# A change to a kernel

A Trainium2 kernel in raw Bass. Each change is traced through the code before it is run; then its result is given, and at the end why.

## The inputs

From the reference program:

~~~python
kernel_name = 'mk_seq_preln_d4_jaxref_r8_5b3041'
~~~

The reference program's inputs, by name, type and shape:

~~~text
L0_attn_x: float32 [4, 256, 512]
L0_attn_Wq: float32 [4096, 512]
L0_attn_Wk: float32 [1024, 512]
L0_attn_Wv: float32 [1024, 512]
L0_attn_Wo: float32 [512, 4096]
L0_ffn_router_w: float32 [4, 512]
L0_ffn_A: float32 [4, 16, 512]
L0_ffn_B: float32 [4, 512, 16]
L1_attn_wq: float32 [512, 512]
L1_attn_wk: float32 [512, 128]
L1_attn_wv: float32 [512, 128]
L1_attn_wo: float32 [512, 512]
L1_ffn_weight: float32 [512, 512]
L1_ffn_lora_A: float32 [8, 512, 16]
L1_ffn_lora_B: float32 [8, 16, 512]
L1_ffn_gw1: float32 [32, 512]
L1_ffn_gb1: float32 [32]
L1_ffn_ln_gamma: float32 [32]
L1_ffn_ln_beta: float32 [32]
L1_ffn_gw2: float32 [8, 32]
L1_ffn_gb2: float32 [8]
L2_attn_wq: float32 [512, 512]
L2_attn_wk: float32 [128, 512]
L2_attn_wv: float32 [128, 512]
L2_attn_wo: float32 [512, 512]
L2_ffn_w1: float32 [1376, 512]
L2_ffn_w3: float32 [1376, 512]
L2_ffn_w2: float32 [512, 1376]
L2_ffn_lora_A1: float32 [16, 512]
L2_ffn_lora_B1: float32 [1376, 16]
L2_ffn_lora_A3: float32 [16, 512]
L2_ffn_lora_B3: float32 [1376, 16]
L2_ffn_lora_A2: float32 [16, 1376]
L2_ffn_lora_B2: float32 [512, 16]
L3_attn_Wq: float32 [512, 512]
L3_attn_bq: float32 [512]
L3_attn_Wk: float32 [256, 512]
L3_attn_bk: float32 [256]
L3_attn_Wv: float32 [256, 512]
L3_attn_bv: float32 [256]
L3_ffn_gate_w: float32 [512, 8]
L3_ffn_up_w: float32 [512, 1024]
L3_ffn_down_w: float32 [1024, 512]
L3_ffn_fc1_w: float32 [512, 256]
L3_ffn_fc2_w: float32 [256, 512]
L3_ffn_expert_w: float32 [256, 256]
L3_ffn_ln_gamma: float32 [512]
L3_ffn_ln_beta: float32 [512]
~~~

## The kernel

This version passes the check below. Parts that the changes do not touch are left out, as marked.

~~~python
from contextlib import ExitStack
import concourse.bass as bass
from concourse import mybir
F32 = mybir.dt.float32
BF16 = mybir.dt.bfloat16
F32R = mybir.dt.float32r
ALU = mybir.AluOpType
ACT = mybir.ActivationFunctionType
AX = mybir.AxisListType
BATCH, SEQ, DIM = 4, 256, 512
P = 128
KC = DIM // P
QT = SEQ // P
TILES = BATCH * QT
# ... lines 15 to 20 left out
HEADS, HD = 32, 16
# ... lines 22 to 26 left out
E0, RANK = 4, 16
E1 = 8
# ... lines 29 to 34 left out
class Chain:
    def __init__(self, eng, sem, per_turn, before=0):
        self.eng, self.sem, self.per, self.before, self.k = eng, sem, per_turn, before, 0
    def start(self, turn):
        self.turn, self.k = turn, 0
    def link(self, ins):
        self.k += 1
        ins.then_inc(self.sem, 1)
        self.eng.wait_ge(self.sem, self.turn * self.per + (self.before + self.k))
    def end(self):
        assert self.k == self.per, (self.k, self.per)
def four_layers(nc, dram, out):
    with ExitStack() as stack:
        def sem(name):
            return stack.enter_context(nc.semaphore(name))
        def keep(name, shape, dtype=F32):
# ... lines 51 to 54 left out
        ident = keep("ident", [P, P])
# ... lines 56 to 63 left out
        top = [base]
        where = {}
        def place(name, shape, dtype=F32, at=None):
            size = 1
            for s in shape[1:]:
                size *= s
            size = (size * (2 if dtype == BF16 else 4) + 63) // 64 * 64
            if at is None:
                at = top[0]
                top[0] += size
            where[name] = at
            return nc.alloc_sbuf_tensor_at(name, shape, dtype, offset=at), at + size
        ps = stack.enter_context(nc.psum_tensor("ps", [P, 8, 512], F32))
# ... lines 77 to 79 left out
        normed = sem("normed")
        rstd_ready = sem("rstd_ready")
        var_ready = sem("var_ready")
        pool_norm_chain = sem("pool_norm_chain")
        flipped = sem("flipped")
        xT_ready = sem("xT_ready")
        residual = sem("residual")
        def updates(sub, b=0):
            return (G0 + sub - 1) * TILES + b * QT
        half_ready = sem("half_ready")
        def norm_stats(dve, sub, b):
            if sub == 0:
                dve.wait_ge(x_in[b], 16 * QT)
            else:
                dve.wait_ge(residual, updates(sub))
            for i in range(QT):
                nc.vector.bn_stats(stats[:, i, :], x[:, bass.ds(b * QT + i, 1), :].rearrange("p a d -> p (a d)"))
            dve.drain()
            for i in range(QT):
                nc.vector.bn_aggr(mean_var[:, i, :], stats[:, i, :]).then_inc(var_ready, 1)
        def norm_apply(dve, sub, b, xn):
            turn = sub * BATCH + b
            for i in range(QT):
                tile = x[:, bass.ds(b * QT + i, 1), :].rearrange("p a d -> p (a d)")
                dve.wait_ge(rstd_ready, turn * QT + (i + 1))
                nc.vector.tensor_scalar(xn[:, i, :], tile, mean_var[:, i, 0:1], rstd[:, i, :],
                                        ALU.subtract, ALU.mult).then_inc(normed, 1)
        def norm_vector(dve, sub, b, xn):
            norm_stats(dve, sub, b)
            norm_apply(dve, sub, b, xn)
# ... lines 110 to 116 left out
        def norm_tensor(pe, sub, b, xn, bank=0, step=1):
            turn = sub * BATCH + b
            for i in range(QT):
                pe.wait_ge(normed, turn * QT + (i + 1))
                for k in range(KC):
                    last = nc.tensor.transpose(ps[:, bank + i * step, k * P:(k + 1) * P], xn[:, i, k * P:(k + 1) * P], ident[:, :])
                last.then_inc(flipped, 1)
        def norm_scalar(act, sub, b, xT, bank=0, step=1):
            turn = sub * BATCH + b
            for i in range(QT):
                act.wait_ge(flipped, turn * QT + (i + 1))
                nc.scalar.activation(xT[:, :, i * P:(i + 1) * P], ps[:, bank + i * step, :].rearrange("p (k t) -> p k t", k=KC),
                                     ACT.Copy).then_inc(xT_ready, 1)
# ... lines 130 to 135 left out
        def split_xT(dve, sub, b, hi, lo, bank, ready, step=1):
# ... lines 137 to 141 left out
        def layer0_attention():
# ... lines 143 to 170 left out
            xn, end = place("l0_xn", [P, QT, DIM])
# ... lines 172 to 240 left out
                    load_groups(sp, "f0")
# ... lines 242 to 259 left out
                    def turn_of(p, more):
                        for n in range(HEADS0):
                            if n + 1 < HEADS0:
                                if (n + 1) % R0 == 0:
                                    add_rope(p, place_of(n + 1) - 1)
                                add_rope(p, place_of(n + 1))
                            s = n % 2
                            pool.wait_ge(sum_inverted, p * HEADS0 + (n + 1))
                            nc.gpsimd.tensor_tensor(prob[:, s, 0:P], prob[:, s, 0:P],
                                                    rowsum[:, s, 0:1].to_broadcast([P, P]), ALU.mult)
                            nc.gpsimd.tensor_tensor(prob[:, s, P:3 * P], prob[:, s, P:3 * P],
                                                    rowsum[:, s, 1:2].to_broadcast([P, 2 * P]), ALU.mult).then_inc(scaled, 1)
                        if more:
                            add_rope(p + 1, 0)
                            add_rope(p + 1, 1)
# ... lines 275 to 515 left out
        top[0] = LAYER0_END
        l0_ar, _ = place("l0_ar", [P, KC, E0 * RANK + E0])
        l0_b, _ = place("l0_b", [P, DIM])
        lower4, _ = place("lower4", [P, E0 * E0])
        top[0] = base
        l1_qkv, _ = place("l1_qkv", [P, KC, DIM + 2 * KV_HEADS[0] * HD])
        l1_wo, _ = place("l1_wo", [P, KC, DIM])
        l1_w, _ = place("l1_w", [P, KC, DIM])
        l1_ag, _ = place("l1_ag", [P, KC, E1 * RANK + 4 * E1])
        l1_b, _ = place("l1_b", [P, DIM])
        l1_gvec, _ = place("l1_gvec", [P, 3 * 4 * E1 + E1])
        l1_gw2, _ = place("l1_gw2", [4 * E1, E1])
        top[0] = base
        l2_w13, _ = place("l2_w13", [P, KC, 2 * HID2])
        l2_w2, _ = place("l2_w2", [P, HC2, DIM])
        l2_a13, _ = place("l2_a13", [P, KC, 96])
        l2_b13, _ = place("l2_b13", [96, HID2])
        l2_a2, _ = place("l2_a2", [P, HC2, RANK])
        l2_b2, _ = place("l2_b2", [96, DIM])
        after = top[0]
        top[0] = base
        l3_up, _ = place("l3_up", [P, KC, INT3])
        l3_down, _ = place("l3_down", [P, IC3, DIM])
        l3_fc1, _ = place("l3_fc1", [P, KC, LAT3 + E3])
        l3_expert, _ = place("l3_expert", [P, LC3, LAT3])
        l3_fc2, _ = place("l3_fc2", [P, LC3, DIM])
        l3_gb, behind3 = place("l3_gb", [P, 2 * DIM])
        top[0] = after
        l2_qkv, _ = place("l2_qkv", [P, KC, DIM + 2 * KV_HEADS[1] * HD])
        l2_wo, _ = place("l2_wo", [P, KC, DIM])
        rope, _ = place("rope", [P, QT, 2, HD])
        lower8, _ = place("lower8", [P, E1 * E1])
        work = top[0]
        l3_qkv, top[0] = place("l3_qkv", [P, KC, DIM + 2 * KV_HEADS[2] * HD], at=after)
        l3_bias, top[0] = place("l3_bias", [P, DIM + 2 * KV_HEADS[2] * HD], at=top[0])
# ... lines 551 to 575 left out
        def await_group(eng, group):
            eng.wait_ge(arrived[group], 16 * len(arriving[group]))
        top[0] = work
        xn, _ = place("xn", [P, QT, DIM])
        xT, _ = place("xT", [P, KC, SEQ])
        attn, _ = place("attn", [P, QT, DIM], at=where["xn"])
        aT, _ = place("aT", [P, KC, SEQ])
        oT, _ = place("oT", [P, UNITS, SEQ])
        SHIFT = STACK
        qsT, _ = place("qsT", [P, HEADS, SEQ], BF16)
        ksT, _ = place("ksT", [P, 16, SEQ], BF16)
        val, _ = place("val", [P, QT, 16, VPAD])
        vf, _ = place("vf", [P, QT, 256])
        negmaxT, _ = place("negmaxT", [96, SEQ], BF16)
        negmax, _ = place("negmax", [P, QT, 3, HEADS], BF16)
        rowmax, _ = place("rowmax", [P, QT, HEADS])
        maxrest, _ = place("maxrest", [P, QT, HEADS])
        rowrcp, _ = place("rowrcp", [P, QT, HEADS])
        qs, _ = place("qs", [P, QT, HEADS, STACK], BF16)
        ks, _ = place("ks", [P, QT, 16, STACK], BF16)
        probT, _ = place("probT", [P, 4, 3 * SEQ])
        qf, _ = place("qf", [P, QT, DIM])
        kf, _ = place("kf", [P, QT, 256])
        rot, _ = place("rot", [P, DIM + 256])
        rest, _ = place("rest", [P, DIM + 256])
# ... lines 601 to 629 left out
        def attention(a, sub, wqkv, wo, weights, bias, early_loads):
# ... lines 631 to 639 left out
            with nc.Block() as block:
# ... lines 641 to 648 left out
                def _(pool):
# ... lines 650 to 655 left out
                    def front(b):
                        norm_gpsimd(pool, sub, b)
                        turn = b + t0
                        for i in range(QT):
                            if rotary:
                                pool.wait_ge(rope_muled, turn * QT + (i + 1))
                                nc.gpsimd.tensor_tensor(qf[:, i, :], qf[:, i, :], rot[:, 0:DIM], ALU.add)
                                nc.gpsimd.tensor_tensor(kf[:, i, 0:kvd], kf[:, i, 0:kvd], rot[:, DIM:DIM + kvd],
                                                        ALU.add).then_inc(qk_float, 1)
# ... lines 665 to 669 left out
                            nc.gpsimd.tensor_tensor(restk, kf[:, i, 0:kvd].rearrange("p (h d) -> p h d", d=HD),
                                                    ks[:, i, 0:kv, HD:2 * HD], ALU.subtract).then_inc(rest_ready, 1)
                            pool.wait_ge(part_cut, turn * 6 + (3 * i + 2))
                            nc.gpsimd.tensor_tensor(restq, restq, qs[:, i, :, 3 * HD:4 * HD], ALU.subtract)
                            nc.gpsimd.tensor_tensor(restk, restk, ks[:, i, 0:kv, 2 * HD:3 * HD],
                                                    ALU.subtract).then_inc(rest_ready, 1)
# ... lines 676 to 679 left out
                def _(dve):
                    def front_rope(b, i):
# ... lines 682 to 699 left out
                        else:
                            nc.vector.tensor_tensor(qf[:, i, :], pq, l3_bias[:, 0:DIM], ALU.add)
                            nc.vector.tensor_tensor(vf[:, i, 0:kvd], ps[:, 7, kvd:2 * kvd], l3_bias[:, DIM + kvd:DIM + 2 * kvd],
                                                    ALU.add).then_inc(v_staged, 1)
                            nc.vector.tensor_tensor(kf[:, i, 0:kvd], pk, l3_bias[:, DIM:DIM + kvd], ALU.add).then_inc(qk_float, 1)
# ... lines 705 to 711 left out
                    def row_maxima(b, i, before=False):
                        turn = b + t0
                        for hg in range(UNITS):
# ... lines 715 to 720 left out
                            nc.vector.reduce_max(out_, s[:, :, :, 0:(i + 1) * P], AX.X).then_inc(maxed, 1)
                        dve.wait_ge(maxed, turn * (2 * UNITS) + (i + 1) * UNITS)
                        nc.vector.tensor_scalar(negmax[:, i, 0, :], rowmax[:, i, :], -1.0, None, ALU.mult).then_inc(max_chain, 1)
                        dve.wait_ge(max_chain, turn * (3 * QT) + (3 * i + 1))
                        nc.vector.scalar_tensor_tensor(maxrest[:, i, :], rowmax[:, i, :], -1.0, negmax[:, i, 0, :],
                                                       ALU.mult, ALU.subtract).then_inc(max_chain, 1)
# ... lines 727 to 729 left out
                        nc.vector.tensor_tensor(negmax[:, i, 2, :], maxrest[:, i, :], negmax[:, i, 1, :],
                                                ALU.subtract).then_inc(negmax_ready, 1)
# ... lines 732 to 734 left out
                    def divide(b, c):
                        turn = b + t0
                        half, i = c // 2, c % 2
# ... lines 738 to 740 left out
                        nc.vector.reciprocal(rcp, o[:, :, HD]).then_inc(rcp_chain, 1)
# ... lines 742 to 745 left out
                    def add_output(b, i):
                        turn = b + t0
                        tile = x[:, bass.ds(b * QT + i, 1), :].rearrange("p a d -> p (a d)")
                        if rotary:
                            dve.wait_ge(out_done, turn * QT + (i + 1))
                            nc.vector.tensor_tensor(tile, ps[:, 4 + i, :], tile, ALU.add).then_inc(residual, 1)
                        else:
                            dve.wait_ge(attn_ready, turn * 4 + 4)
                            view = tile.rearrange("p (g k d) -> p k g d", g=rep, d=HD)
                            nc.vector.tensor_tensor(view, view, attn[:, i, :].rearrange("p (k g d) -> p k g d", g=rep, d=HD),
                                                    ALU.add).then_inc(residual, 1)
# ... lines 757 to 784 left out
                    await_group(dve, "a1" if rotary else bias)
# ... lines 786 to 801 left out
                def _(act):
                    def stage_values(b, i):
                        if rotary:
                            act.wait_ge(rope_muled, (b + t0) * QT + (i + 1))
                            nc.scalar.activation(vf[:, i, 0:kvd], ps[:, 7, kvd:2 * kvd], ACT.Copy).then_inc(v_staged, 1)
                    def cut(b, i, part, pieces=(0, 1)):
# ... lines 808 to 821 left out
                        half = HEADS // 2
# ... lines 823 to 825 left out
                        if 1 in pieces:
                            nc.scalar.activation(k4[:, :, rows_k, :], k3.to_broadcast([P, kv, n, HD]), ACT.Copy).then_inc(part_cut, 1)
# ... lines 828 to 834 left out
                    def keep_values(b, last_turn):
# ... lines 836 to 838 left out
                        nc.scalar.activation(val[:, :, 0:kv, 0:HD], vf[:, :, 0:kvd].rearrange("p i (h d) -> p i h d", d=HD),
                                             ACT.Copy).then_inc(val_ready, 1)
                    def exps(b, e):
# ... lines 842 to 846 left out
                        nc.scalar.activation(probT[:, e % 4, :], ps[:, bank:bank + 2, :].rearrange("p a t -> p (a t)")[:, 0:3 * SEQ],
                                             ACT.Exp, scale=SCALES[a]).then_inc(exped, 1)
# ... lines 849 to 851 left out
                    def back(b, more):
# ... lines 853 to 871 left out
                        if rotary:
                            for i in range(QT):
                                act.wait_ge(attn_flipped, turn * QT + (i + 1))
                                nc.scalar.activation(aT[:, :, i * P:(i + 1) * P], ps[:, 6 + i, :].rearrange("p (k t) -> p k t", k=KC),
                                                     ACT.Copy).then_inc(aT_ready, 1)
# ... lines 877 to 887 left out
                def _(pe):
# ... lines 889 to 959 left out
                    def flip_output(b, c):
                        half, i = c // 2, c % 2
                        pe.wait_ge(oT_ready, (b + t0) * UNITS + 4 * (half + 1))
# ... lines 963 to 973 left out
                    def back(b, more, before):
                        turn = b + t0
                        for hg in range(UNITS):
                            score(b, 0, hg)
                            if hg == 1 and more:
                                if before:
                                    pe.wait_ge(aT_ready, turn * QT)
                                norm_tensor(pe, sub, b + 1, xn, 6)
                            if hg % 2 and before:
                                output_piece(b - 1, 0, hg // 2)
                        for hg in range(UNITS):
# ... lines 985 to 987 left out
                            if hg == 5:
                                if before:
                                    pe.wait_ge(residual, updates(sub, b - 1) + 1)
# ... lines 991 to 993 left out
                        if before:
                            pe.wait_ge(residual, updates(sub, b - 1) + 2)
# ... lines 996 to 1022 left out
                        if rotary:
                            for i in range(QT):
                                pe.wait_ge(attn_ready, turn * 4 + (3 + i))
                                for k in range(KC):
                                    last = nc.tensor.transpose(ps[:, 6 + i, k * P:(k + 1) * P], attn[:, i, k * P:(k + 1) * P], ident[:, :])
# ... lines 1028 to 1031 left out
                    await_group(pe, weights)
                    pe.wait_ge(val_set, 3 * a + 3)
                    norm_tensor(pe, sub, 0, xn, 6)
                    for i in range(QT):
                        project_q(0, i)
                        project_kv(0, i)
                    flip_stack(0, range(2 * SU))
                    pe.wait_ge(stackT_vector, su0 + SU)
                    pe.wait_ge(stackT_scalar, su0 + SU)
                    back(0, True, False)
                    with pe.Fori(1, BATCH - 1) as b:
                        back(b, True, rotary)
                    back(BATCH - 1, False, rotary)
                    if rotary:
                        for i in range(QT):
                            for k in range(KC):
                                output_piece(BATCH - 1, i, k)
        top[0] = work + QT * DIM * 4 + KC * SEQ * 4
        logits, _ = place("logits", [P, QT, E1])
# ... lines 1051 to 1063 stand in the diff
        topg, _ = place("topg", [P, TILES, 2])
        weighed, _ = place("weighed", [P, TILES, 2, E1])
        wexp, _ = place("wexp", [P, TILES, E1])
        counts, _ = place("counts", [P, 2 * E1])
        ones, _ = place("ones", [P, P])
        hid, _ = place("hid", [P, QT, 4 * E1])
        hidT, _ = place("hidT", [4 * E1, SEQ])
        hstats, _ = place("hstats", [P, QT, 6])
        hmv, _ = place("hmv", [P, QT, 2])
        hrstd, _ = place("hrstd", [P, QT, 1])
        gap, _ = place("gap", [P, QT, 2])
        parts = after + (DIM + 2 * KV_HEADS[2] * HD) * KC * 4
        top[0] = parts
        w13_hi, _ = place("w13_hi", [P, KC, 2 * HID2], F32R)
        w2_hi, _ = place("w2_hi", [P, HC2, DIM], F32R)
        a13_hi, _ = place("a13_hi", [P, KC, 96], F32R)
        a2_hi, _ = place("a2_hi", [P, HC2, RANK], F32R)
        b13_parts, _ = place("b13_parts", [96, HID2], F32R)
        w13_lo, w2_lo, a13_lo, a2_lo = (place(f"{n}_lo", shape, F32R, at=at)[0] for n, shape, at in (
            ("w13", [P, KC, 2 * HID2], where["l2_w13"]), ("w2", [P, HC2, DIM], where["l2_w2"]),
            ("a13", [P, KC, 96], where["l2_a13"]), ("a2", [P, HC2, RANK], where["l2_a2"])))
        xn2, _ = place("xn2", [P, QT, DIM])
        xT2_hi, _ = place("xT2_hi", [P, KC, SEQ], F32R)
        xT2_lo, _ = place("xT2_lo", [P, KC, SEQ], F32R)
        lowT, _ = place("lowT", [96, 2, SEQ], F32R)
        low2T, _ = place("low2T", [96, SEQ])
        lmask, _ = place("lmask", [96, 2])
        tanh_, _ = place("tanh_", [P, 2, SEQ])
        gate_, _ = place("gate_", [P, 2, SEQ])
        g_hi, _ = place("g_hi", [P, 4, SEQ], F32R)
        g_lo, _ = place("g_lo", [P, 4, SEQ], F32R)
        top[0] = behind3
        up_hi, _ = place("up_hi", [P, KC, INT3], F32R)
        down_hi, _ = place("down_hi", [P, IC3, DIM], F32R)
        fc1_hi, _ = place("fc1_hi", [P, KC, LAT3 + E3], F32R)
        expert_hi, _ = place("expert_hi", [P, LC3, LAT3], F32R)
        fc2_hi, _ = place("fc2_hi", [P, LC3, DIM], F32R)
        up_lo, down_lo, fc1_lo, expert_lo, fc2_lo = (place(f"{n}_lo", shape, F32R, at=at)[0] for n, shape, at in (
# ... lines 1102 to 1104 left out
        xn3, _ = place("xn3", [P, QT, DIM])
        xT3_hi, _ = place("xT3_hi", [P, KC, SEQ], F32R)
        xT3_lo, _ = place("xT3_lo", [P, KC, SEQ], F32R)
        lat_hi, _ = place("lat_hi", [P, LC3, SEQ], F32R)
        lat_lo, _ = place("lat_lo", [P, LC3, SEQ], F32R)
        exp_hi, _ = place("exp_hi", [P, LC3, SEQ], F32R)
        exp_lo, _ = place("exp_lo", [P, LC3, SEQ], F32R)
        logitsT, _ = place("logitsT", [E3, SEQ])
        logits3, _ = place("logits3", [P, QT, E3])
        top8, _ = place("top8", [P, QT, E3])
        routing, _ = place("routing", [P, QT])
        relu_, _ = place("relu_", [P, 2, SEQ])
        square, _ = place("square", [P, 2, SEQ])
        h_hi, _ = place("h_hi", [P, 4, SEQ], F32R)
        h_lo, _ = place("h_lo", [P, 4, SEQ], F32R)
        shared, _ = place("shared", [P, QT, DIM])
        ystats, _ = place("ystats", [P, QT, 6])
        ymv, _ = place("ymv", [P, QT, 2])
        yrstd, _ = place("yrstd", [P, QT, 1])
        tensors["lmask"] = lmask
        lo_ready = sem("xT_lo_ready")
        def each_turn(eng, turn_of):
            turn_of(0, True, True)
            with eng.Fori(1, BATCH - 1) as b:
                turn_of(b, False, True)
# ... lines 1130 to 1146 stand in the diff
        def each_but_last(eng, turn_of):
            with eng.Fori(0, BATCH - 1) as b:
                turn_of(b, True)
            turn_of(BATCH - 1, False)
        def layer0_feed_forward(sub):
            mid_done = sem("f0_mid_done")
            mid_kept = sem("f0_mid_kept")
            chain_sem = sem("f0_chain")
            shifted = sem("f0_shifted")
            exped0 = sem("f0_exped")
            gated = sem("f0_gated")
            mid_flipped = sem("f0_mid_flipped")
            midT_ready = sem("f0_midT_ready")
            done = sem("f0_done")
            EA = E0 * RANK
            with nc.Block() as block:
                @block.sync
                def _(sp):
                    load_groups(sp, "a1")
                @block.gpsimd
                def _(pool):
                    nc.gpsimd.memset(mid[:, :, :], 0.0).then_inc(val_set0, 1)
                    norm_gpsimd(pool, sub, 0)
                    with pool.Fori(1, BATCH) as b:
# ... lines 1171 to 1249 stand in the diff
            main_done = sem("f1_main_done")
            main_added = sem("f1_main_added")
            logits_kept = sem("f1_logits_kept")
            chain_sem = sem("f1_chain")
            hvar = sem("f1_hvar")
            pool_chain = sem("f1_pool_chain")
            hrstd_ready = sem("f1_hrstd_ready")
            hid_ready = sem("f1_hid_ready")
            hid_flipped = sem("f1_hid_flipped")
            hidT_ready = sem("f1_hidT_ready")
            logits_done = sem("f1_logits_done")
            gap_ready = sem("f1_gap_ready")
            gap_exped = sem("f1_gap_exped")
# ... lines 1263 to 1267 left out
            mid_flipped = sem("f1_mid_flipped")
            midT_ready = sem("f1_midT_ready")
            done = sem("f1_done")
            EA, HG = E1 * RANK, 4 * E1
            with nc.Block() as block:
                @block.gpsimd
                def _(pool):
                    nc.gpsimd.memset(ones[:, :], 1.0).then_inc(ones_set, 1)
                    def turn_of(b, more):
                        pool.wait_ge(hvar, b + 1)
                        nc.gpsimd.tensor_tensor(hrstd[:, :, 0], hmv[:, :, 1], eps[:, :].to_broadcast([P, QT]), ALU.add).then_inc(pool_chain, 1)
                        pool.wait_ge(pool_chain, b + 1)
                        nc.gpsimd.tensor_tensor(hrstd[:, :, 0], hrstd[:, :, 0], minus_half[:, :].to_broadcast([P, QT]),
                                                ALU.pow).then_inc(hrstd_ready, 1)
                        if more:
                            norm_gpsimd(pool, sub, b + 1)
                    norm_gpsimd(pool, sub, 0)
                    each_but_last(pool, turn_of)
                @block.vector
                def _(dve):
                    await_group(dve, "f1")
                    chain = Chain(dve, chain_sem, 14)
                    gb1, gamma, beta, gb2 = (l1_gvec[:, HG * j:HG * j + (HG if j < 3 else E1)] for j in range(4))
                    def turn_of(b, more):
                        chain.start(b)
                        dve.wait_ge(low_done, b + 1)
                        for i in range(QT):
                            nc.vector.tensor_tensor(hid[:, i, :], ps[:, 4 + i, EA:EA + HG], gb1, ALU.add)
# ... lines 1296 to 1302 left out
                        for i in range(QT):
                            last = nc.vector.tensor_copy(tmp1[:, bass.ds(b * QT + i, 1), :].rearrange("p a d -> p (a d)"), ps[:, 4 + i, 0:EA])
                        last.then_inc(low_kept, 1)
                        if more:
                            norm_stats(dve, sub, b + 1)
                        dve.wait_ge(hrstd_ready, b + 1)
                        for i in range(QT):
                            last = nc.vector.tensor_scalar(hid[:, i, :], hid[:, i, :], hmv[:, i, 0:1], hrstd[:, i, :],
                                                           ALU.subtract, ALU.mult)
                        chain.link(last)
                        chain.link(nc.vector.tensor_tensor(hid[:, :, :], hid[:, :, :], gamma.unsqueeze(1).to_broadcast([P, QT, HG]), ALU.mult))
                        chain.link(nc.vector.tensor_tensor(hid[:, :, :], hid[:, :, :], beta.unsqueeze(1).to_broadcast([P, QT, HG]), ALU.add))
                        nc.vector.tensor_scalar(hid[:, :, :], hid[:, :, :], 0.0, None, ALU.max).then_inc(hid_ready, 1)
                        if more:
                            norm_apply(dve, sub, b + 1, xn)
                        dve.wait_ge(main_done, b + 1)
                        for i in range(QT):
                            nc.vector.tensor_tensor(tile_of(b, i), ps[:, 2 + i, :], tile_of(b, i), ALU.add).then_inc(main_added, 1)
                        dve.wait_ge(logits_done, b + 1)
                        nc.vector.tensor_tensor(logits[:, :, :], ps[:, 7, 0:QT * E1].rearrange("p (i e) -> p i e", e=E1),
                                                gb2.unsqueeze(1).to_broadcast([P, QT, E1]), ALU.add).then_inc(logits_kept, 1)
                        dve.wait_ge(logits_kept, b + 1)
                        rank_experts(chain, E1, lower8)
                        pick = [chosen[:, bass.ds(b * QT, QT), c, :] for c in range(2)]
                        for c in range(2):
                            last = nc.vector.tensor_scalar(pick[c], ranks[:, :, :], float(c), None, ALU.is_equal)
# ... lines 1329 to 1333 left out
                        nc.vector.tensor_tensor(gap[:, :, 1], gap[:, :, 1], gap[:, :, 0], ALU.subtract).then_inc(gap_ready, 1)
# ... lines 1335 to 1342 left out
                    dve.wait_ge(main_added, TILES)
# ... lines 1344 to 1357 left out
                    nc.vector.tensor_tensor(t3, t3, wexp[:, :, :].rearrange("p t e -> p (t e)").unsqueeze(2)
                                            .to_broadcast([P, TILES * E1, RANK]), ALU.mult).then_inc(weighted, 1)
                    tail.k += 1
                    tail.end()
                    for T in range(TILES):
                        dve.wait_ge(done, T + 1)
                        nc.vector.tensor_tensor(x[:, T, :], ps[:, 4 + T % 4, :], x[:, T, :], ALU.add).then_inc(residual, 1)
                @block.scalar
                def _(act):
                    def turn_of(b, more):
                        act.wait_ge(hid_flipped, b + 1)
                        nc.scalar.activation(hidT[:, :], ps[0:HG, 6, 0:SEQ], ACT.Copy).then_inc(hidT_ready, 1)
                        if more:
                            norm_scalar(act, sub, b + 1, xT)
                        act.wait_ge(gap_ready, b + 1)
                        nc.scalar.activation(gap[:, :, 1], gap[:, :, 1], ACT.Exp).then_inc(gap_exped, 1)
                    norm_scalar(act, sub, 0, xT)
                    each_but_last(act, turn_of)
                    for half in range(2):
                        act.wait_ge(mid_flipped, half + 1)
                        nc.scalar.activation(midT1[:, 4 * half:4 * half + 4, :], ps[:, 1 + half, :].rearrange("p (t c) -> p t c", t=4),
                                             ACT.Copy).then_inc(midT_ready, 1)
                @block.tensor
                def _(pe):
                    await_group(pe, "f1")
# ... lines 1383 to 1389 left out
                    def turn_of(b, more, first=False):
                        pe.wait_ge(xT_ready, (b + sub * BATCH) * QT + QT)
                        if not first:
                            pe.wait_ge(low_kept, b)
                        times_x(b, l1_ag, 4).then_inc(low_done, 1)
                        if not first:
                            pe.wait_ge(main_added, b * QT)
                        times_x(b, l1_w, 2).then_inc(main_done, 1)
                        pe.wait_ge(hid_ready, b + 1)
                        for i in range(QT):
                            last = nc.tensor.transpose(ps[0:HG, 6, i * P:(i + 1) * P], hid[:, i, :], ident[:, :])
                        last.then_inc(hid_flipped, 1)
                        if more:
                            norm_tensor(pe, sub, b + 1, xn)
                        pe.wait_ge(hidT_ready, b + 1)
                        if not first:
                            pe.wait_ge(logits_kept, b)
                        for i in range(QT):
                            last = nc.tensor.matmul(ps[:, 7, i * E1:(i + 1) * E1], hidT[:, i * P:(i + 1) * P], l1_gw2[:, :], start=True, stop=True)
                        last.then_inc(logits_done, 1)
# ... lines 1410 to 1415 left out
                    pe.wait_ge(chain_sem, BATCH * 14)
# ... lines 1417 to 1419 left out
                    for half in range(2):
                        for T in range(4 * half, 4 * half + 4):
                            last = nc.tensor.transpose(ps[:, 1 + half, (T % 4) * P:(T % 4 + 1) * P], tmp1[:, T, :], ident[:, :])
                        last.then_inc(mid_flipped, 1)
                    for T in range(TILES):
                        pe.wait_ge(midT_ready, T // 4 + 1)
                        if T >= 4:
                            pe.wait_ge(residual, updates(sub) + T - 3)
                        nc.tensor.matmul(ps[:, 4 + T % 4, :], midT1[:, T, :], l1_b[:, :], start=True, stop=True).then_inc(done, 1)
        def layer2_feed_forward(sub):
# ... lines 1430 to 1443 left out
            done = sem("f2_done")
# ... lines 1445 to 1450 left out
            with nc.Block() as block:
# ... lines 1452 to 1458 left out
                    def turn_of(b, first, more):
                        for c in range(HC2):
                            r = rows(c)
                            pool.wait_ge(g_hi_ready, b * HC2 + (c + 1))
                            subtract_high(nc.gpsimd, g_lo[0:r, c % 4, :], gate_[0:r, c % 2, :], g_hi[0:r, c % 4, :]).then_inc(g_lo_ready, 1)
                            if more and c == 4:
                                norm_gpsimd(pool, sub, b + 1)
                    each_turn(pool, turn_of)
                @block.vector
                def _(dve):
# ... lines 1469 to 1475 left out
                    def turn_of(b, first, more):
# ... lines 1477 to 1481 left out
                        for c in range(HC2):
# ... lines 1483 to 1486 left out
                            nc.vector.scalar_tensor_tensor(tanh_[0:r, s, :], tanh_[0:r, s, :], 1.0, ps[0:r, bank, 0:SEQ],
                                                           ALU.add, ALU.mult).then_inc(half_done, 1)
# ... lines 1489 to 1491 left out
                            nc.vector.scalar_tensor_tensor(gate_[0:r, s, :], tanh_[0:r, s, :], 0.5, ps[0:r, bank, SEQ:2 * SEQ],
                                                           ALU.mult, ALU.mult).then_inc(g_ready, 1)
# ... lines 1494 to 1499 left out
                        dve.wait_ge(done, b + 1)
                        for i in range(QT):
                            nc.vector.tensor_tensor(tile_of(b, i), ps[:, i, :], tile_of(b, i), ALU.add).then_inc(residual, 1)
                    await_group(dve, "f2")
                    await_group(dve, "f2_mask")
# ... lines 1505 to 1514 left out
                def _(act):
                    def cut_chunk(c):
# ... lines 1517 to 1520 left out
                        nc.scalar.activation(w2_hi[0:r, c, :], l2_w2[0:r, c, :], ACT.Copy).then_inc(hi_cut, 1)
                    def high_gate(b, c):
# ... lines 1523 to 1526 left out
                        else:
                            act.wait_ge(residual, updates(sub, b))
                        nc.scalar.activation(g_hi[0:r, c % 4, :], gate_[0:r, c % 2, :], ACT.Copy).then_inc(g_hi_ready, 1)
                    def turn_of(b, first, more):
                        act.wait_ge(low_done, b + 1)
                        for j in range(2):
                            last = nc.scalar.activation(lowT[:, j, :], ps[0:96, 6, 0:SEQ], ACT.Copy, scale=lmask[:, j:j + 1])
                        last.then_inc(low_hi_ready, 1)
                        for c in range(HC2):
                            r, s, bank = rows(c), c % 2, 2 + c % 4
                            if first and c + AHEAD < HC2:
                                cut_chunk(c + AHEAD)
                            act.wait_ge(up_done, b * HC2 + (c + 1))
                            if not (first and c < 2):
                                act.wait_ge(g_ready, b * HC2 + (c - 1))
                            nc.scalar.activation(tanh_[0:r, s, :], ps[0:r, bank, 0:SEQ], ACT.Tanh, scale=0.5).then_inc(tanhed, 1)
                            if c >= 1:
                                high_gate(b, c - 1)
                        if more:
                            norm_scalar(act, sub, b + 1, xT2_hi, XBANK)
                        high_gate(b, HC2 - 1)
                        act.wait_ge(down_done, b * HC2 + HC2)
                        nc.scalar.activation(low2T[0:RANK, :], ps[0:RANK, 7, 0:SEQ], ACT.Copy, scale=2.0).then_inc(low2_ready, 1)
                    await_group(act, "f2")
                    await_group(act, "f2_mask")
                    act.wait_ge(zeroed, 1)
                    nc.scalar.activation(a13_hi[:, :, :], l2_a13[:, :, :], ACT.Copy)
                    nc.scalar.activation(b13_parts[:, :], l2_b13[:, :], ACT.Copy).then_inc(hi_cut, 1)
# ... lines 1555 to 1559 left out
                def _(pe):
                    def xT_parts(k):
                        return xT2_hi[:, k, :], xT2_lo[:, k, :]
                    def turn_of(b, first, more):
# ... lines 1564 to 1584 left out
                        def down(c):
                            r, s = rows(c), c % 4
                            pe.wait_ge(g_lo_ready, b * HC2 + (c + 1))
                            if c == 0:
                                pe.wait_ge(residual, updates(sub, b))
# ... lines 1590 to 1605 left out
                        last.then_inc(done, 1)
                    await_group(pe, "f2")
# ... lines 1608 to 1610 left out
        def layer3_feed_forward(sub):
# ... lines 1612 to 1629 left out
            chain_sem = sem("f3_chain")
# ... lines 1631 to 1641 left out
            with nc.Block() as block:
                @block.sync
                def _(sp):
                    with sp.Fori(0, BATCH) as b:
                        for i in range(QT):
                            sp.wait_ge(final, b * QT + (i + 1))
                            sp.dma_start(out[bass.ds(b * QT + i, 1), :, :].rearrange("a p d -> p (a d)"), tile_of(b, i)).then_inc(stored, 16)
                    sp.wait_ge(stored, 16 * TILES)
                @block.gpsimd
                def _(pool):
                    norm_gpsimd(pool, sub, 0)
                    def turn_of(b, first, more):
                        for c in range(IC3):
                            pool.wait_ge(relued, b * IC3 + (c + 1))
                            if not (first and c < 2):
                                pool.wait_ge(h_lo_ready, b * IC3 + (c - 1))
                            nc.gpsimd.tensor_tensor(square[:, c % 2, :], relu_[:, c % 2, :], relu_[:, c % 2, :], ALU.mult).then_inc(squared, 1)
                            if more and c == 4:
                                norm_gpsimd(pool, sub, b + 1)
                        pool.wait_ge(yvar, b + 1)
                        nc.gpsimd.tensor_tensor(yrstd[:, :, 0], ymv[:, :, 1], eps[:, :].to_broadcast([P, QT]), ALU.add).then_inc(pool_chain, 1)
                        pool.wait_ge(pool_chain, b + 1)
                        nc.gpsimd.tensor_tensor(yrstd[:, :, 0], yrstd[:, :, 0], minus_half[:, :].to_broadcast([P, QT]),
                                                ALU.pow).then_inc(yrstd_ready, 1)
# ... lines 1666 to 1755 left out
                    def turn_of(b, first, more):
                        act.wait_ge(lat_done, b + 1)
                        nc.scalar.activation(lat_hi[:, :, :], ps[:, 2, :].rearrange("p (m t) -> p m t", m=LC3), ACT.Copy).then_inc(lat_hi_ready, 1)
                        nc.scalar.activation(logitsT[:, :], ps[0:E3, 3, 0:SEQ], ACT.Copy).then_inc(logitsT_ready, 1)
                        act.wait_ge(expert_done, b + 1)
                        nc.scalar.activation(exp_hi[:, :, :], ps[:, 4, :].rearrange("p (m t) -> p m t", m=LC3), ACT.Copy).then_inc(exp_hi_ready, 1)
                        for c in range(IC3):
                            if first and c + AHEAD < IC3:
                                cut_chunk(c + AHEAD)
                            act.wait_ge(up_done, b * IC3 + (c + 1))
                            if not (first and c < 2):
                                act.wait_ge(squared, b * IC3 + (c - 1))
                            nc.scalar.activation(relu_[:, c % 2, :], ps[:, bank_of(c), 0:SEQ], ACT.Relu).then_inc(relued, 1)
                            if c >= 1:
                                high_square(b, first, c - 1)
                        if more:
                            norm_scalar(act, sub, b + 1, xT3_hi, *XBANK)
                        high_square(b, first, IC3 - 1)
                        act.wait_ge(down_done, b * IC3 + IC3)
                        if not first:
                            act.wait_ge(final, b * QT)
                        for i in range(QT):
                            nc.scalar.activation(shared[:, i, :], ps[:, i, :], ACT.Copy).then_inc(shared_kept, 1)
# ... lines 1779 to 1866 left out
def _tables():
# ... lines 1868 to 1893 left out
    for e in (4, 8):
        low = np.tril(np.ones((e, e), np.float32), -1).reshape(1, e * e)
# ... lines 1896 to 1958 left out
~~~

## The check

Each version is built for the chip and then run in the instruction-level simulator with its race detector on. The run must end, and the outputs must be finite and agree with the reference within bounds. A version can fail by a data race, a semaphore race, a deadlock, NaN or inf, wrong values, a read of memory that it has not written, or a refusal by the build. The simulator fills memory that was never written with NaN and refuses most reads of bytes that still belong to an earlier tile.

## Change 1, to the kernel above

~~~diff
--- before.py
+++ after.py
@@ -1051,13 +1051,14 @@
         beats, _ = place("beats", [P, QT, E1 * E1])
         ties, _ = place("ties", [P, QT, E1 * E1])
         ranks, _ = place("ranks", [P, QT, E1])
-        gates, _ = place("gates", [P, QT, E1])
-        top_logit, _ = place("top_logit", [P, QT])
-        gate_sum, _ = place("gate_sum", [P, QT])
-        mid, _ = place("mid", [P, QT, P])
-        raw_mid, _ = place("raw_mid", [P, QT, E0 * RANK])
-        midT, _ = place("midT", [P, SEQ])
         here = top[0]
+        logits0, beats0, ties0, ranks0, gates0 = (place(f"{name}0", [P, TILES, n])[0] for name, n in (
+            ("logits", E0), ("beats", E0 * E0), ("ties", E0 * E0), ("ranks", E0), ("gates", E0)))
+        top_logit, _ = place("top_logit", [P, TILES])
+        gate_sum, _ = place("gate_sum", [P, TILES])
+        mid, _ = place("mid", [P, TILES, P])
+        midT, _ = place("midT", [P, TILES, P])
+        top[0] = here
         tmp1, _ = place("tmp1", [P, TILES, E1 * RANK])
         midT1, _ = place("midT1", [P, TILES, P])
         chosen, _ = place("chosen", [P, TILES, 2, E1])
@@ -1130,17 +1131,18 @@
             turn_of(BATCH - 1, False, False)
         def tile_of(b, i):
             return x[:, bass.ds(b * QT + i, 1), :].rearrange("p a d -> p (a d)")
-        def rank_experts(chain, E, lower):
+        def rank_experts(chain, E, lower, logits=logits, beats=beats, ties=ties, ranks=ranks):
+            tiles = logits.shape[1]
             lg = logits[:, :, 0:E]
-            f = lg.unsqueeze(2).to_broadcast([P, QT, E, E])
-            e = lg.unsqueeze(3).to_broadcast([P, QT, E, E])
+            f = lg.unsqueeze(2).to_broadcast([P, tiles, E, E])
+            e = lg.unsqueeze(3).to_broadcast([P, tiles, E, E])
             bt = beats[:, :, 0:E * E].rearrange("p i (e f) -> p i e f", f=E)
             ti = ties[:, :, 0:E * E].rearrange("p i (e f) -> p i e f", f=E)
-            for i in range(QT):
+            for i in range(tiles):
                 nc.vector.tensor_tensor(bt[:, i], f[:, i], e[:, i], ALU.is_gt)
                 last = nc.vector.tensor_tensor(ti[:, i], f[:, i], e[:, i], ALU.is_equal)
             chain.link(last)
-            low = lower[:, :].unsqueeze(1).to_broadcast([P, QT, E * E])
+            low = lower[:, :].unsqueeze(1).to_broadcast([P, tiles, E * E])
             chain.link(nc.vector.tensor_tensor(ties[:, :, 0:E * E], ties[:, :, 0:E * E], low, ALU.mult))
             chain.link(nc.vector.tensor_tensor(beats[:, :, 0:E * E], beats[:, :, 0:E * E], ties[:, :, 0:E * E], ALU.add))
             chain.link(nc.vector.reduce_sum(ranks[:, :, 0:E], bt, AX.X))
@@ -1171,79 +1173,81 @@
                         norm_gpsimd(pool, sub, b)
                 @block.vector
                 def _(dve):
+                    def turn_of(b, more):
+                        if more:
+                            norm_vector(dve, sub, b + 1, xn)
+                        dve.wait_ge(mid_done, b + 1)
+                        nc.vector.tensor_copy(logits0[:, bass.ds(b * QT, QT), :], ps[:, 2:4, EA:EA + E0])
+                        nc.vector.tensor_copy(mid[:, bass.ds(b * QT, QT), 0:EA], ps[:, 2:4, 0:EA]).then_inc(mid_kept, 1)
                     await_group(dve, "f0")
                     dve.wait_ge(val_set0, 1)
-                    chain = Chain(dve, chain_sem, 11)
-                    def turn_of(b, more):
-                        chain.start(b)
-                        dve.wait_ge(mid_done, b + 1)
-                        lg, gt = logits[:, :, 0:E0], gates[:, :, 0:E0]
-                        chain.link(nc.vector.tensor_copy(lg, ps[:, 2:4, EA:EA + E0]))
-                        nc.vector.tensor_copy(raw_mid[:, :, :], ps[:, 2:4, 0:EA]).then_inc(mid_kept, 1)
-                        if more:
-                            norm_stats(dve, sub, b + 1)
-                        rank_experts(chain, E0, lower4)
-                        chain.link(nc.vector.tensor_scalar(ranks[:, :, 0:E0], ranks[:, :, 0:E0], 1.5, None, ALU.is_lt))
-                        chain.link(nc.vector.reduce_max(top_logit[:, :], lg, AX.X))
-                        nc.vector.tensor_tensor(gt, lg, top_logit[:, :].unsqueeze(2).to_broadcast([P, QT, E0]),
-                                                ALU.subtract).then_inc(shifted, 1)
-                        if more:
-                            norm_apply(dve, sub, b + 1, xn)
-                        dve.wait_ge(exped0, b + 1)
-                        chain.link(nc.vector.tensor_tensor(gt, gt, ranks[:, :, 0:E0], ALU.mult))
-                        chain.link(nc.vector.reduce_sum(gate_sum[:, :], gt, AX.X))
-                        chain.link(nc.vector.reciprocal(gate_sum[:, :], gate_sum[:, :]))
-                        chain.link(nc.vector.scalar_tensor_tensor(gt, gt, 4.0, gate_sum[:, :].unsqueeze(2).to_broadcast([P, QT, E0]),
-                                                                  ALU.mult, ALU.mult))
-                        for i in range(QT):
-                            last = nc.vector.tensor_tensor(mid[:, i, 0:EA].rearrange("p (e r) -> p e r", r=RANK),
-                                                           raw_mid[:, i, :].rearrange("p (e r) -> p e r", r=RANK),
-                                                           gt[:, i, :].unsqueeze(2).to_broadcast([P, E0, RANK]), ALU.mult)
-                        last.then_inc(gated, 1)
-                        chain.end()
-                        dve.wait_ge(done, b + 1)
-                        for i in range(QT):
-                            nc.vector.tensor_tensor(tile_of(b, i), ps[:, 6 + i, :], tile_of(b, i), ALU.add).then_inc(residual, 1)
                     norm_vector(dve, sub, 0, xn)
                     each_but_last(dve, turn_of)
+                    dve.wait_ge(mid_kept, BATCH)
+                    chain = Chain(dve, chain_sem, 9)
+                    chain.start(0)
+                    rank_experts(chain, E0, lower4, logits0, beats0, ties0, ranks0)
+                    chain.link(nc.vector.tensor_scalar(ranks0[:, :, :], ranks0[:, :, :], 1.5, None, ALU.is_lt))
+                    chain.link(nc.vector.reduce_max(top_logit[:, :], logits0[:, :, :], AX.X))
+                    nc.vector.tensor_tensor(gates0[:, :, :], logits0[:, :, :], top_logit[:, :].unsqueeze(2).to_broadcast([P, TILES, E0]),
+                                            ALU.subtract).then_inc(shifted, 1)
+                    dve.wait_ge(exped0, 1)
+                    chain.link(nc.vector.tensor_tensor(gates0[:, :, :], gates0[:, :, :], ranks0[:, :, :], ALU.mult))
+                    chain.link(nc.vector.reduce_sum(gate_sum[:, :], gates0[:, :, :], AX.X))
+                    chain.link(nc.vector.reciprocal(gate_sum[:, :], gate_sum[:, :]))
+                    chain.end()
+                    nc.vector.scalar_tensor_tensor(gates0[:, :, :], gates0[:, :, :], 4.0, gate_sum[:, :].unsqueeze(2).to_broadcast([P, TILES, E0]),
+                                                   ALU.mult, ALU.mult).then_inc(shifted, 1)
+                    dve.wait_ge(shifted, 2)
+                    for half in range(2):
+                        m3 = mid[:, 4 * half:4 * half + 4, 0:EA].rearrange("p t (e r) -> p t e r", r=RANK)
+                        for t in range(4):
+                            last = nc.vector.tensor_tensor(m3[:, t], m3[:, t], gates0[:, 4 * half + t, :].unsqueeze(2).to_broadcast([P, E0, RANK]),
+                                                           ALU.mult)
+                        last.then_inc(gated, 1)
+                    for T in range(TILES):
+                        dve.wait_ge(done, T + 1)
+                        nc.vector.tensor_tensor(x[:, T, :], ps[:, 4 + T % 4, :], x[:, T, :], ALU.add).then_inc(residual, 1)
                 @block.scalar
                 def _(act):
-                    def turn_of(b, more):
-                        act.wait_ge(shifted, b + 1)
-                        nc.scalar.activation(gates[:, :, 0:E0], gates[:, :, 0:E0], ACT.Exp).then_inc(exped0, 1)
-                        if more:
-                            norm_scalar(act, sub, b + 1, xT)
-                        act.wait_ge(mid_flipped, b + 1)
-                        nc.scalar.activation(midT[:, :], ps[:, 4, 0:SEQ], ACT.Copy).then_inc(midT_ready, 1)
                     norm_scalar(act, sub, 0, xT)
-                    each_but_last(act, turn_of)
+                    with act.Fori(1, BATCH) as b:
+                        norm_scalar(act, sub, b, xT)
+                    act.wait_ge(shifted, 1)
+                    nc.scalar.activation(gates0[:, :, :], gates0[:, :, :], ACT.Exp).then_inc(exped0, 1)
+                    for half in range(2):
+                        act.wait_ge(mid_flipped, half + 1)
+                        nc.scalar.activation(midT[:, 4 * half:4 * half + 4, :], ps[:, half, :].rearrange("p (t c) -> p t c", t=4),
+                                             ACT.Copy).then_inc(midT_ready, 1)
                 @block.tensor
                 def _(pe):
-                    await_group(pe, "f0")
-                    def route(b):
+                    def turn_of(b, more, first=False):
                         pe.wait_ge(xT_ready, (b + sub * BATCH) * QT + QT)
+                        if not first:
+                            pe.wait_ge(mid_kept, b)
                         for i in range(QT):
                             for k in range(KC):
                                 last = nc.tensor.matmul(ps[:, 2 + i, 0:EA + E0], xT[:, k, i * P:(i + 1) * P], l0_ar[:, k, :],
                                                         start=(k == 0), stop=(k == KC - 1))
                         last.then_inc(mid_done, 1)
-                    def turn_of(b, more):
                         if more:
                             norm_tensor(pe, sub, b + 1, xn)
-                            pe.wait_ge(mid_kept, b + 1)
-                            route(b + 1)
-                        pe.wait_ge(gated, b + 1)
-                        for i in range(QT):
-                            last = nc.tensor.transpose(ps[:, 4, i * P:(i + 1) * P], mid[:, i, :], ident[:, :])
+                    await_group(pe, "f0")
+                    norm_tensor(pe, sub, 0, xn)
+                    turn_of(0, True, True)
+                    with pe.Fori(1, BATCH - 1) as b:
+                        turn_of(b, True)
+                    turn_of(BATCH - 1, False)
+                    for half in range(2):
+                        pe.wait_ge(gated, half + 1)
+                        for T in range(4 * half, 4 * half + 4):
+                            last = nc.tensor.transpose(ps[:, half, (T % 4) * P:(T % 4 + 1) * P], mid[:, T, :], ident[:, :])
                         last.then_inc(mid_flipped, 1)
-                        pe.wait_ge(midT_ready, b + 1)
-                        pe.wait_ge(residual, updates(sub, b))
-                        for i in range(QT):
-                            last = nc.tensor.matmul(ps[:, 6 + i, :], midT[:, i * P:(i + 1) * P], l0_b[:, :], start=True, stop=True)
-                        last.then_inc(done, 1)
-                    norm_tensor(pe, sub, 0, xn)
-                    route(0)
-                    each_but_last(pe, turn_of)
+                    for T in range(TILES):
+                        pe.wait_ge(midT_ready, T // 4 + 1)
+                        if T >= 4:
+                            pe.wait_ge(residual, updates(sub) + T - 3)
+                        nc.tensor.matmul(ps[:, 4 + T % 4, :], midT[:, T, :], l0_b[:, :], start=True, stop=True).then_inc(done, 1)
         def layer1_feed_forward(sub):
             low_done = sem("f1_low_done")
             low_kept = sem("f1_low_kept")
~~~

### Trace

1. The hunks in order.
   - Placement: `gates`, `raw_mid` and the QT-sized `mid`/`midT`/`top_logit`/`gate_sum` go. TILES-sized versions and `logits0`..`gates0` start at `here`, and `top[0] = here` lays the layer-1 buffers over them.
   - `rank_experts`: takes buffers as arguments, with `tiles` from the shape.
   - Vector: each turn does `norm_vector(b + 1)`, then copies banks 2,3 into `logits0` and `mid`. Gating happens once at the end, with a chain of 9.
   - Scalar: four norm turns, one Exp, two evacuations of banks 0,1.
   - Tensor: four routing turns on banks 2,3, then eight transposes into banks 0,1 and eight matmuls into banks 4..7.

2. Space at `here`, rounded to 64 B: logits0 128, beats0 512, ties0 512, ranks0 128, gates0 128, top_logit 64, gate_sum 64, mid 8*128*4 = 4096, midT 4096, total 9728 B. Layer 1 lays over it tmp1 4096, midT1 4096, chosen 512, topg 64, weighed 512, wexp 256, counts 64, ones 512, which is 10112 B before `hid`. The end of the address range therefore does not rise because of the layer-0 set. Whether `l0_ar`, `l0_b` or `lower4` at `LAYER0_END` lie under it depends on left-out lines.

3. First writes of the new buffers. `mid` is cleared whole by Pool, and `dve.wait_ge(val_set0, 1)` precedes the Vector copies. Columns 0:64 are then written and columns 64:128 stay zero, so the transposes read defined data. `logits0` is filled at tiles 0,1 / 2,3 / 4,5 / 6,7. `midT` is written in full 128-column blocks. Nothing is read unwritten.

4. Chain count. `rank_experts` links 4 (equality, mult, add, reduce_sum). Then is_lt 5, reduce_max 6, product 7, sum 8, reciprocal 9. `Chain(dve, chain_sem, 9)` agrees with `chain.end()`. The last multiply increments `shifted` to 2 and the Vector queue waits for 2. Could Scalar's `wait_ge(shifted, 1)` be met by that second increment? Vector issues it only after `wait_ge(exped0, 1)`, which Scalar raises after its own wait. That is unambiguous.

5. Routing banks. PE turn 0 writes banks 2,3 and raises mid_done to 1; Vector waits 1, copies, and raises mid_kept to 1. PE turn 1 waits `mid_kept, b` = 1 before overwriting; turn 3 waits 3. The final `wait_ge(mid_kept, BATCH)` means 4, reached at the last copy. The logits copy precedes the incrementing copy on the strict FIFO Vector queue, and the wait sits after both.

6. Transpose banks 0,1 and `xT`. At turn b, PE waits xT_ready for both tiles of b, so Scalar has finished reading banks 0,1 before `norm_tensor(b + 1)` writes them. Scalar writes `xT` for b+1 only after `flipped` for b+1, raised by transposes behind turn b's matmuls. The tensor page states that matmuls complete in program order, so this reuse is covered.

7. The third shared buffer is `xn`: Vector writes it, PE reads it. What holds Vector's write for b+1 until PE has transposed b? In the removed code turn b began with `dve.wait_ge(mid_done, b + 1)`. PE's `route(b)` came after `norm_tensor(b)`, so mid_done = b+1 proved that `xn` of b had been consumed. `norm_apply(b + 1)` stood behind that wait.

8. The new turn puts the wait second:
   `norm_vector(dve, sub, b + 1, xn)`
   `dve.wait_ge(mid_done, b + 1)`
   First trip: Vector does `norm_vector(0)` (normed = base+2), then immediately `norm_vector(1)`. `norm_stats` waits `residual, updates(sub)`, satisfied before the block's first norm. It then drains and raises var_ready. `norm_apply` waits `rstd_ready` and writes `xn[:, 0, :]`. Meanwhile PE waits normed and reads `xn[:, i, ...]` for b = 0. Its completion shows in `flipped`, which Scalar waits on. No printed Vector wait in this path concerns `flipped`, `xT_ready` or mid_done of turn 0.

9. Does the Pool leg close it? Pool runs `norm_gpsimd(pool, sub, b)` in a loop with no other printed wait in this block. Its body is left out, so a wait on `flipped` inside it cannot be excluded by sight. The data it needs is `mean_var` via `var_ready`, raised by Vector itself, so that path carries nothing from PE.

10. Middle trip, b = 1: before `norm_apply(2)` Vector has seen mid_done = 1, that is, matmuls of turn 0. In PE order these stand ahead of `norm_tensor(1)`. The transposes of `xn` for b = 1 are after the increment, so the write for 2 is unordered against them. b = 2 repeats this with mid_done = 2 against `norm_tensor(3)`. The last turn has no norm. The known guard is one turn too old in each trip, and for `norm_vector(1)` absent.

11. Could timing hide it? A 512-column statistic pass for two tiles, the aggregation and the Pool power usually outlast four transposes, so values would probably be right. PE may, however, be held by `await_group(pe, "f0")` before `norm_tensor(0)`, and Vector's own group wait gives no bound on PE's progress. The detector needs an order, and elapsed time is not one.

12. Remaining places. Gating: Vector writes `mid` blocks and raises gated per half; PE waits half+1. `mid_flipped` and `midT_ready` run 1,2. Output banks 4..7: T = 4 waits updates(sub)+1, T = 7 waits updates(sub)+4, each the add that read the same bank. Residual still rises 8 in the block, so later counts stand. Vector's final tensor_tensor has one PSUM input, which is legal. No cycle appears: Vector's `norm_vector(b + 1)` depends only on Pool, and PE's waits depend on earlier copies.

13. Weighing: counts, chain, banks and shapes agree. The finding is the write of `xn` for the next batch, which lost the `mid_done` wait in front of it and is unordered with PE's transposes in trips 0 to 2. Deadlock and wrong values rank below it. The forecast is a data race on `xn`, with the unseen body of `norm_gpsimd` the only reservation.

Verdict before the run: it fails with a data race (chance of passing: 12 in 100).

### Result

The version failed with a data race.

~~~text
RaceCondition: Single-core race (core 0)
WRITE(xn_77) without proper synchronization with prior op READ(xn_77) which is PE instruction #4257, but this WRITE is only synchronized with PE instructions through #4256.
Prior Instruction I-6364 :  PE Matmult wait:S[normed]>=9 out=[dt.float32@ps_set:[[4096, 128], [1, 128]]] in=[dt.float32@ident_set:[[128, 128], [1, 128]], dt.float32@xn_77_set:[[1024, 128], [1, 128]]] start_tensor_calc=True stop_tensor_calc=True is_transpose=True tile_size=(128, 128) tile_position=(0, 0) 
Current Instruction I-6240 : DVE TensorScalarPtr wait:S[rstd_ready]>=R[DVE_tmp_6237] out=[dt.float32@xn_77_set:[[1024, 128], [1, 512]]] in=[dt.float32@x_set:R[DVE_tmp_6219][[4096, 128], [1, 512]], dt.float32@mean_var_set:[[4, 128], [1, 1]], dt.float32@rstd_set:[[2, 128], [1, 1]]] op0=AluOpType.subtract reverse0=False op1=AluOpType.mult reverse1=False apply_transpose=False is_tensor_scalar_addr=False is_scalar_tensor_tensor=False is_tensor_tensor_scan=False negate_second_output=False  update:S[normed]++1
~~~

## Trying a fix

Steps 7 to 10 found it. The WRITE of `xn_77` is Vector's `norm_apply(b + 1)`; the READ is PE #4257, a transpose waiting `normed` >= 9, batch 0's. The write is ordered only through #4256. `mid_done` of b+1 must precede it, as before the change.

~~~diff
--- before.py
+++ after.py
@@ -1175,7 +1175,7 @@
                 def _(dve):
                     def turn_of(b, more):
+                        dve.wait_ge(mid_done, b + 1)
                         if more:
                             norm_vector(dve, sub, b + 1, xn)
-                        dve.wait_ge(mid_done, b + 1)
                         nc.vector.tensor_copy(logits0[:, bass.ds(b * QT, QT), :], ps[:, 2:4, EA:EA + E0])
                         nc.vector.tensor_copy(mid[:, bass.ds(b * QT, QT), 0:EA], ps[:, 2:4, 0:EA]).then_inc(mid_kept, 1)
~~~

PE raises `mid_done` to b+1 behind `norm_tensor(b)`, so every trip's write of `xn` now follows both tiles' transposes. No count or address moves. No cycle arises: PE's turn b needs only the normed batch b and `mid_kept` of b, both raised before this wait. The remaining risk is a second race behind the first, perhaps between the new buffers and left-out loads; the printed gating and bank waits look complete. Chance of passing: 90 in 100.

The patched version passed the check.

The run confirms that the `xn` race is gone and shows no second fault; the patched version was not run on a chip. The patch cures the fault with more order than needed: statistics and normalisation of b+1 now also follow batch b's routing matmuls. A wait between `norm_stats` and `norm_apply` would spare the statistics. The try's "`mid_done` of b+1 must precede it" is too strict: a wait for batch b's `flipped` count, which the last transpose of each tile raises, would also order the write. The forecast's "needs only" is false: PE also runs `pe.wait_ge(xT_ready, ...)`, which Scalar raises. Scalar waits there for `flipped` of batch b, which PE raises before that wait, so this adds no cycle.

## Why change 1 failed

The rule comes from the code and the message: `xn` holds one batch, so Vector may write b+1 only after PE has transposed b. Before the change, `norm_apply` came after the `mid_done` wait, and `route(b)` behind `norm_tensor(b)`.

A chip could be harmed: the overview page says engines run in parallel and unsynced access to the same memory is a real hazard. No version was run on a chip, so corrupted transposes were not observed.

The trace in hindsight. The forecast was right. Steps 7 and 8 decided it: the lost `mid_done` guard on `xn`, first met by `norm_vector(1)`.

Step 10 is false in "b = 2 repeats this with mid_done = 2 against `norm_tensor(3)`". At b = 2 Vector writes batch 3 over batch 2, so the unordered reader is `norm_tensor(2)`; `norm_tensor(3)` needs that write.

Step 9 rested on the left-out body of `norm_gpsimd`; the message settles that it brings no order with the transposes. Step 11's "usually outlast four transposes" is a guess about time, not run. Its example of a late PE is also wrong: `await_group(dve, "f0")` stands before `norm_vector(0)` and waits for the same count, so that group can no longer hold PE once Vector writes `xn`. Step 12's "PE's waits depend on earlier copies" leaves out PE's waits for `normed` and `xT_ready`. The patched version keeps the counts, banks and placements of steps 2 to 6 and 12, and the simulator reported no fault in them.

To carry over. When work on the next batch is hoisted above a wait in a kernel with a single staging buffer, check whether that wait also proved that the other engine had finished reading the buffer, and name the wait that proves it in every loop trip, the first included.
